# A change to a kernel

A Trainium2 kernel in raw Bass. Each change is traced through the code before it is run; then its result is given, and at the end why.

## The inputs

From the reference program:

~~~python
kernel_name = 'mk_conv_attn_hybrid_d2_conv_nchw128_1d9f73'
~~~

The reference program's inputs, by name, type and shape:

~~~text
x: float32 [4, 128, 64, 64]
L0_conv_pe: float32 [4096, 128]
L0_conv_norm_g: float32 [128]
L0_conv_norm_b: float32 [128]
L0_conv_conv1_w: float32 [128, 1, 3, 3]
L0_conv_conv1_b: float32 [128]
L0_conv_ca1_w: float32 [32, 128]
L0_conv_ca2_w: float32 [128, 32]
L0_conv_conv2_w: float32 [128, 1, 3, 3]
L0_conv_conv2_b: float32 [128]
L0_conv_head_w: float32 [1, 128]
L0_conv_head_b: float32 [1]
L0_conv_in_proj_w: float32 [512, 128]
L0_conv_conv1d_w: float32 [256, 4]
L0_conv_conv1d_b: float32 [256]
L0_conv_x_proj_w: float32 [40, 256]
L0_conv_dt_proj_w: float32 [256, 8]
L0_conv_dt_proj_b: float32 [256]
L0_conv_A_log: float32 [256, 16]
L0_conv_D: float32 [256]
L0_conv_out_proj_w: float32 [128, 256]
L1_attn_W_qkv: float32 [128, 384]
L1_attn_W_out: float32 [128, 128]
L1_attn_b_out: float32 [128]
L1_ffn_router_w: float32 [128, 8]
L1_ffn_router_b: float32 [8]
L1_ffn_expert_w: float32 [8, 128, 128]
L1_ffn_expert_b: float32 [8, 128]
~~~

## The kernel

This version passes the check below. Parts that the changes do not touch are left out, as marked.

~~~python
import numpy as np
import concourse.bass as bass
from concourse import mybir
from contextlib import ExitStack
F32, BF16, F16, I32 = mybir.dt.float32, mybir.dt.bfloat16, mybir.dt.float16, mybir.dt.int32
ALU, ACT, AX = mybir.AluOpType, mybir.ActivationFunctionType, mybir.AxisListType
B, C, H, W = 4, 128, 64, 64
L = H * W
PS = 4
NP_ = (H // PS) * (W // PS)
TT = NP_ // 128
OFF = PS * PS
NT = TT * OFF
DI, DS, DR, DC = 2 * C, 16, C // 16, 4
HD = DI // 128
CH = 512
NCH = L // CH
PW = W + 2
HEADS, DH = 4, 32
# ... lines 20 to 26 stand in the diff
        self.eng, self.sem, self.n = eng, sem, 0
    def __call__(self, ins):
        self.n += 1
        ins.then_inc(self.sem, 1)
        self.eng.wait_ge(self.sem, self.n)
class Kernel:
    def __init__(self, nc, ctx, ins, out, batches=B):
        self.nc, self.ctx, self.ins, self.out, self.batches = nc, ctx, ins, out, batches
        self.sems = {}
        self.sem("stored")
        def sb(name, shape, dt=F32):
            return ctx.enter_context(nc.sbuf_tensor(name, shape, dt))
        self.ident = sb("ident", [128, 128])
        self.group = sb("group", [128, 32, 4])
        self.wz = sb("wz", [128, DI])
        self.wx = sb("wx", [128, DI])
        self.taps = sb("taps", [128, HD, DC])
        self.xpw = sb("xpw", [128, HD, 128])
        self.dtw = sb("dtw", [128, DI])
        self.sel = sb("sel", [128, 32, 128], BF16)
        self.pick = sb("pick", [128, 2, HEADS, 128], F16)
        self.outw = sb("outw", [128, HD, C])
        self.wqkv = sb("wqkv", [128, 3 * C])
        self.wout = sb("wout", [128, C])
        self.expw = sb("expw", [128, NE, C])
        self.expb = sb("expb", [128, 4, C])
        self.routw = sb("routw", [128, 32])
        self.dmat = sb("dmat", [128, HD, 128])
        self.iota = sb("iota", [128, NP_], BF16)
        self.lower = sb("lower", [128, TT, NP_], BF16)
        self.rowmask = sb("rowmask", [128, NCH, 32], BF16)
        self.hwin = sb("hwin", [128, 33])
        self.owin = sb("owin", [128, 33])
        self.ca1 = sb("ca1", [128, C // 4])
        self.ca2 = sb("ca2", [C // 4, C])
        self.ones = sb("ones", [128, 128])
        self.cols = sb("cols", [128, 32])
        self.ones16 = sb("ones16", [128, 128], BF16)
        self.outb = sb("outb", [128, C], BF16)
        self.convw = sb("convw", [128, 2, 9])
        self.amat = sb("amat", [128, HD, DS])
        self.rtb = sb("rtb", [128, NE])
        self.rank8 = sb("rank8", [128, NE])
        self.perm = sb("perm", [128, TT, NP_])
        self.permt = sb("permt", [128, TT, NP_])
        self.hlast = sb("hlast", [128, DS, HD, 1])
        self.small = sb("small", [128, 160])
        self.flag = sb("flag", [1, 1], I32)
        self.R = sb("arena", [128, ARENA])
        self.ps = ctx.enter_context(nc.psum_tensor("ps", [128, 8 * CH], F32))
    def sem(self, name):
        if name not in self.sems:
            self.sems[name] = self.ctx.enter_context(self.nc.semaphore(name))
        return self.sems[name]
    def clear(self, but=0):
        nums = sorted(s.num for s in self.sems.values())
        self.nc.all_engine_barrier(sems_to_clear=range(nums[but], nums[-1] + 1))
    def ready_table(self, act, func, n):
        if n > 1:
            act.wait_ge(self.sem("table_ready"), n - 1)
        act.activation(self.small[:, S_WARM:S_WARM + 1], self.ones[:, 0:1], func).then_inc(self.sem("table_ready"), 1)
    def load_x(self, sp, b, done):
        for i in range(4):
            sp.dma_start(self.at(X_AT + i * L // 4, L // 4), self.ins["x"][b, :, i * L // 4:(i + 1) * L // 4]).then_inc(done, 16)
        sp.wait_ge(done, 64)
    def bank(self, n, cols=CH, at=0):
        return self.ps[:, n * CH + at:n * CH + at + cols]
    def at(self, off, n):
        return self.R[:, off:off + n]
C_B1, C_B2, C_G, C_NB, C_HB, C_CB, C_DTB, C_D, C_ONE = 0, 1, 2, 3, 4, 5, 7, 9, 11
def patch_order(image, t, y):
    rows = H // TT
    v = image[:, t * rows * W:(t + 1) * rows * W].rearrange("p (h y w x) -> p y x h w", y=PS, w=W // PS, x=PS)
    return v[:, y]
def patch_tiles(tiles, t, y):
    n = PS * 128
    at = (t * PS + y) * n
    return tiles[:, at:at + n].rearrange("p (x h w) -> p x h w", x=PS, w=W // PS)
def setup(k):
    nc, w = k.nc, k.ins
# ... lines 107 to 143 left out
    with nc.Block() as block:
# ... lines 145 to 154 left out
        def _(pool):
# ... lines 156 to 170 left out
            for w in range(2):
                v = k.pick[:, w, :, 64 * w:64 * w + 64].rearrange("p h (g r) -> p h g r", g=2)
                step(pool.affine_select(out=v, in_=v, compare_op=ALU.not_equal, fill=1.0,
                                        base=0, pattern=[[-32, HEADS], [0, 2], [-1, 32]], channel_multiplier=1))
# ... lines 175 to 219 left out
    S = k.small
# ... lines 221 to 474 left out
XC_AT, SZ_AT, DBC_AT, XI_AT = 0, 8192, 16384, 20480
# ... lines 476 to 506 left out
        bank = k.bank(self.dt_banks[h])
# ... lines 508 to 524 left out
        bank, bias = k.bank(self.dt_banks[h]), k.cols[:, C_DTB + h:C_DTB + h + 1]
# ... lines 526 to 986 left out
def unsort(k, b):
    nc = k.nc
    projected, om, x, xp = k.at(SZ_AT, L), k.at(DBC_AT, L), k.at(0, L), k.at(4096, L)
# ... lines 990 to 1003 left out
    with nc.Block() as block:
# ... lines 1005 to 1014 left out
        def _(pe):
            for g in order:
                for j in range(4):
                    first = (g // PS) * 128 * OFF + 4 * (g % PS) + j
                    last = pe.transpose(k.bank(g, 128, 128 * j), projected[:, first:first + 127 * OFF + 1:OFF], k.ident[:, :])
# ... lines 1020 to 1103 left out
def stack_heads(k, sp, to, high_at, low_at, high_groups, a, b, done):
    hi, lo = (k.at(at, L // 2).bitcast(F16) for at in (high_at, low_at))
    stack = k.at(to, 2 * L).bitcast(F16).rearrange("p (h n) -> p h n", h=HEADS)
    for g in range(4):
        src = hi if g in high_groups else lo
        for h in range(HEADS):
            sp.dma_start(stack[32 * g:32 * g + 32, h, a:b], src[32 * h:32 * h + 32, a:b]).then_inc(done, 16)
def first_queries(k):
    return k.at(Q0_AT, 2 * CH).bitcast(F16).rearrange("p (h n) -> p h n", h=HEADS)
class Projected:
    def __init__(self, k):
# ... lines 1115 to 1122 left out
        S = k.small
# ... lines 1124 to 1127 left out
        self.q0_split, self.q0_mm, self.q0_s, self.max_s = (k.sem(n) for n in ("q0_split", "q0_mm", "q0_stacked", "maxima"))
# ... lines 1129 to 1131 left out
    def tensor(self, pe):
# ... lines 1133 to 1145 left out
        for h in range(HEADS):
# ... lines 1147 to 1154 left out
    def scalar(self, act):
# ... lines 1156 to 1173 left out
        for h in range(HEADS):
            act.wait_ge(self.q0_mm, h + 1)
            act.activation(first_queries(k)[:, h, :], k.bank(h), ACT.Copy).then_inc(self.q0_s, 1)
        act.wait_ge(self.flag_s, 1)
    def vector(self, dve):
# ... lines 1179 to 1212 left out
        dve.tensor_scalar(k.flag[0:1, 0:1], k.bank(7, 1)[0:1, :], (SAFE / SCALE) ** 2 / C, None, ALU.is_gt).then_inc(self.flag_s, 1)
# ... lines 1214 to 1230 left out
    def sync(self, sp):
# ... lines 1232 to 1241 left out
        for s in self.key_s:
            sp.wait_ge(s, 4 * HEADS * 16)
        sp.wait_ge(k.sem("q_rest"), 4 * HEADS * 16)
def staged_queries(k):
    return [k.at(STAGE_AT + i * 2 * CH, 2 * CH).bitcast(F16).rearrange("p (h n) -> p h n", h=HEADS) for i in range(2)]
def attend(k, projected):
    qs, ks = (k.at(a, 2 * L).bitcast(F16).rearrange("p (h n) -> p h n", h=HEADS) for a in (QS_AT, KS_AT))
    q_now, staged_s = staged_queries(k), [k.sem("q_even_staged"), k.sem("q_odd_staged")]
# ... lines 1250 to 1263 left out
        before, p = (0, p + NPAIR) if p < 0 else (NA, p)
        return c * NA + (before + sum(i // 2 not in direct for i in range(p + 1)))
    def tensor(pe):
        def ones_by(t, start, stop):
            for h in range(HEADS):
# ... lines 1269 to 1271 left out
        def weigh(c, j):
# ... lines 1273 to 1279 left out
            for h in range(HEADS):
# ... lines 1281 to 1288 left out
        def body(c, q, queries):
            for j in range(NJ):
                for a in range(2):
                    p = 2 * j + a
                    pe.wait_ge(exp_s, c * NPAIR + (p + (2 if p in (1, NPAIR - 1) else 1)))
                    if first(c) and p < 2:
                        pe.wait_ge(projected.q0_s, 2 * a + 2)
                    if first(c) and a == 0 and j * 128 in key_parts:
                        pe.wait_ge(projected.key_s[key_parts.index(j * 128)], 4 * HEADS * 16)
# ... lines 1298 to 1308 left out
                if j in (3, 4):
                    weigh(c, 2 * j - 6)
                    weigh(c, 2 * j - 5)
                if j >= 5:
                    weigh(c, j - 1)
        def staged(c, i, n):
            pe.wait_ge(staged_s[i], n * 16)
            body(c, i, q_now[i])
        body(0, 0, first_queries(k))
        with pe.Fori(0, NCH // 2 - 1) as cc:
            staged(cc * 2 + 1, 1, cc + 1)
            staged(cc * 2 + 2, 0, cc + 1)
        staged(NCH - 1, 1, NCH // 2)
        weigh(NCH - 1, NJ - 1)
        finish(NCH - 1, (NCH - 1) % 2)
    def scalar(act):
        def keep_output(c):
            act.wait_ge(pv_s, c * NJ + (NJ + 4))
            act.activation(ao[:, cols_of(c)], k.bank(O), ACT.Copy).then_inc(o_s, 1)
        def body(c):
            for p in range(NPAIR):
                act.wait_ge(s_mm, c * NPAIR + (p + 1))
                act.wait_ge(pv_s, c * NJ + (p // 2 + 1))
                act.wait_ge(acc_s, summed(c, p - 8))
                act.activation(probs[p % 8], k.bank(2 * group[p], 2 * CH), ACT.Exp, scale=SCALE / SPLIT ** 2).then_inc(exp_s, 1)
                if p == 2 and not first(c):
                    keep_output(c - 1)
        act.sem_inc(exp_s, 3)
        body(0)
        with act.Fori(1, NCH) as c:
            body(c)
        keep_output(NCH - 1)
    def vector(dve):
        def divide(c):
            dve.wait_ge(l_mm, c + 1)
            dve.reciprocal(rl, k.bank(LS)).then_inc(l_s, 1)
            dve.wait_ge(l_s, c + 1)
            dve.wait_ge(o_s, c + 1)
            dve.tensor_tensor(ao[:, cols_of(c)], ao[:, cols_of(c)], rl, ALU.mult).then_inc(norm_s, 1)
        def body(c, q):
            acc = sums[q]
            for p in range(NPAIR):
                if p // 2 in direct:
                    continue
                dve.wait_ge(exp_s, c * NPAIR + (p + 1 + 3))
                if p < 2:
                    dve.tensor_copy(acc[p % 2], probs[p % 8]).then_inc(acc_s, 1)
                else:
                    dve.wait_ge(acc_s, summed(c, p) - 2)
                    dve.tensor_tensor(acc[p % 2], acc[p % 2], probs[p % 8], ALU.add).then_inc(acc_s, 1)
                if p == 5 and not first(c):
                    divide(c - 1)
        dve.sem_inc(pv_s, 4)
        dve.sem_inc(acc_s, NA)
        body(0, 0)
        with dve.Fori(0, NCH // 2 - 1) as cc:
            body(cc * 2 + 1, 1)
            body(cc * 2 + 2, 0)
        body(NCH - 1, 1)
        divide(NCH - 1)
    return tensor, scalar, vector
def attend_guarded(k, projected):
    qs, ks = (k.at(a, 2 * L).bitcast(F16).rearrange("p (h n) -> p h n", h=HEADS) for a in (QS_AT, KS_AT))
    v, ao = k.at(V_AT, L), k.at(TNT_AT, L)
    probs = [k.at(8192 + i * 2 * CH, 2 * CH) for i in range(4)]
    mb = k.at(12288, HEADS * CH).rearrange("p (h n) -> p h n", h=HEADS)
    diag, mcol = k.at(14336, 128), k.small[:, 150:151]
    acc = [k.at(SUM_AT + i * 2 * CH, 2 * CH) for i in range(2)]
    rl = k.at(RL_AT, CH)
    NJ, NPAIR, NR = L // 128, 2 * (L // 128), HEADS * CH // 128
    row_mm, max_s, diag_s, spread_mm, mb_s, s_mm, shift_s, exp_s, pv_s, acc_s, l_mm, l_s, norm_s = (k.sem(n) for n in (
        "rows_mm", "max_ready", "diag_ready", "max_spread", "max_saved", "scores_mm", "shifted", "probs_ready", "pv_mm",
        "probs_summed", "sums_mm", "sums_inverse", "chunk_normed"))
    O, LS = 6, 7
    def tensor(pe):
        def weigh(c, j):
            pe.wait_ge(exp_s, c * NPAIR + (2 * j + 2))
            for h in range(HEADS):
                last = pe.matmul(k.ps[32 * h:32 * h + 32, O * CH:(O + 1) * CH], v[:, j * 128 + 32 * h:j * 128 + 32 * h + 32],
                                 probs[(2 * j + h // 2) % 4][:, (h % 2) * CH:(h % 2 + 1) * CH],
# ... lines 1389 to 1394 stand in the diff
            pe.wait_ge(norm_s, c + 1)
            for r in range(NR):
                h, i = r // 4, r % 4
                pe.wait_ge(mb_s, c * NR + (r + 1))
                for g in range(NCH):
                    last = pe.matmul(k.bank(g), qs[:, h, bass.ds(c * CH + 128 * i, 128)], ks[:, h, g * CH:(g + 1) * CH],
                                     start=True, stop=True)
                last.then_inc(row_mm, 1)
                pe.wait_ge(diag_s, c * NR + (r + 1))
                pe.matmul(k.bank(0, 128), k.ones[:, :], diag, start=True, stop=True).then_inc(spread_mm, 1)
            pe.wait_ge(mb_s, c * NR + (NR + 1))
            for j in range(NJ):
                for a in range(2):
                    p = 2 * j + a
                    pe.wait_ge(shift_s, c * NPAIR + (p + 1 if p >= 3 else 3))
                    for e in range(2):
                        h = 2 * a + e
                        last = pe.matmul(k.bank(2 * (p % 3) + e), ks[:, h, j * 128:(j + 1) * 128], qs[:, h, bass.ds(c * CH, CH)],
                                         start=True, stop=True)
                    last.then_inc(s_mm, 1)
                if j >= 1:
                    weigh(c, j - 1)
            weigh(c, NJ - 1)
            pe.wait_ge(acc_s, c * NPAIR + NPAIR)
            for h in range(HEADS):
                last = pe.matmul(k.ps[32 * h:32 * h + 32, LS * CH:(LS + 1) * CH], k.ones[:, 0:32],
                                 acc[h // 2][:, (h % 2) * CH:(h % 2 + 1) * CH], start=True, stop=True, tile_position=(0, 32 * h))
            last.then_inc(l_mm, 1)
    def scalar(act):
        with act.Fori(0, NCH) as c:
            for p in range(NPAIR):
                act.wait_ge(shift_s, c * NPAIR + (p + 1 + 3))
                act.activation(probs[p % 4], probs[p % 4], ACT.Exp, scale=SCALE / SPLIT ** 2).then_inc(exp_s, 1)
    def vector(dve):
        dve.sem_inc(mb_s, 1)
        dve.sem_inc(shift_s, 3)
        dve.sem_inc(pv_s, 2)
        dve.sem_inc(norm_s, 1)
        with dve.Fori(0, NCH) as c:
            for r in range(NR):
                h, i = r // 4, r % 4
                dve.wait_ge(row_mm, c * NR + (r + 1))
                dve.reduce_max(mcol, k.ps[:, :], axis=AX.X).then_inc(max_s, 1)
                dve.wait_ge(max_s, c * NR + (r + 1))
                dve.tensor_scalar(diag, k.ident[:, :], mcol, None, ALU.mult).then_inc(diag_s, 1)
                dve.wait_ge(spread_mm, c * NR + (r + 1))
                dve.tensor_copy(mb[:, h, 128 * i:128 * i + 128], k.bank(0, 128)).then_inc(mb_s, 1)
            dve.wait_ge(mb_s, c * NR + (NR + 1))
            def add(p):
                dve.wait_ge(exp_s, c * NPAIR + (p + 1))
                if p < 2:
                    dve.tensor_copy(acc[p], probs[p % 4]).then_inc(acc_s, 1)
                else:
                    dve.wait_ge(acc_s, c * NPAIR + (p - 1))
                    dve.tensor_tensor(acc[p % 2], acc[p % 2], probs[p % 4], ALU.add).then_inc(acc_s, 1)
            for p in range(NPAIR):
                a = p % 2
                dve.wait_ge(s_mm, c * NPAIR + (p + 1))
                dve.wait_ge(pv_s, c * NJ + (p // 2 + 1))
                if p >= 4:
                    dve.wait_ge(acc_s, c * NPAIR + (p - 3))
                dve.tensor_tensor(probs[p % 4].rearrange("p (e n) -> p e n", e=2),
                                  k.bank(2 * (p % 3), 2 * CH).rearrange("p (e n) -> p e n", e=2),
                                  mb[:, 2 * a:2 * a + 2, :], ALU.subtract).then_inc(shift_s, 1)
                if p >= 1:
                    add(p - 1)
            add(NPAIR - 1)
            dve.wait_ge(l_mm, c + 1)
            dve.reciprocal(rl, k.bank(LS)).then_inc(l_s, 1)
            dve.wait_ge(l_s, c + 1)
            dve.wait_ge(pv_s, c * NJ + (NJ + 2))
            dve.tensor_tensor(ao[:, bass.ds(c * CH, CH)], k.bank(O), rl, ALU.mult).then_inc(norm_s, 1)
            dve.wait_ge(norm_s, c + 2)
    return tensor, scalar, vector
def attention(k):
    projected = Projected(k)
    guarded, bounded = attend_guarded(k, projected), attend(k, projected)
    with k.nc.Block() as block:
        @block.gpsimd
        def _(pool):
            projected.gpsimd(pool)
        @block.sync
        def _(sp):
            projected.sync(sp)
            staged_s = [k.sem("q_even_staged"), k.sem("q_odd_staged")]
            qs = k.at(QS_AT, 2 * L).bitcast(F16).rearrange("p (h n) -> p h n", h=HEADS)
# ... lines 1481 to 1486 stand in the diff
        @block.tensor
        def _(pe):
            projected.tensor(pe)
            need = pe.value_load(k.flag[0:1, 0:1], min_val=0, max_val=1)
            with pe.If(need == 1):
                guarded[0](pe)
            with pe.Else():
                bounded[0](pe)
            pe.drain()
        @block.scalar
        def _(act):
            projected.scalar(act)
            need = act.value_load(k.flag[0:1, 0:1], min_val=0, max_val=1)
            with act.If(need == 1):
                guarded[1](act)
            with act.Else():
                bounded[1](act)
            act.drain()
        @block.vector
        def _(dve):
            projected.vector(dve)
            need = dve.value_load(k.flag[0:1, 0:1], min_val=0, max_val=1)
            with dve.If(need == 1):
                guarded[2](dve)
            with dve.Else():
                bounded[2](dve)
            dve.drain()
    k.clear()
def ffn(k, b):
    nc = k.nc
    t1, tn, tnt, img = k.at(T_AT, L), k.at(TN_AT, L), k.at(0, L), k.at(X1_AT, L)
    E0 = 8192
    names = ("ex", "c1", "oh1", "e2", "oh2", "gate", "tmp")
    small = {n: k.at(E0 + i * 256, NT * NE).rearrange("p (i e) -> p i e", e=NE) for i, n in enumerate(names)}
    gpad = k.at(E0 + 2048, NT * 32).rearrange("p (i e) -> p i e", e=32)
    gt = k.at(E0 + 3072, 1024)
    lt = k.at(E0 + 8448, 2 * CH)
    cols = k.at(E0 + 4096, 256)
    m1, m2, den = (cols[:, i * NT:(i + 1) * NT] for i in range(3))
    tn_s, tr, tr_ev, lg, lc, ex_s = (k.sem(n) for n in ("ln_done", "tr_done", "tnt_ready", "logits_mm", "logits_ready", "exp_done"))
    gp, gz, gtm, gte = (k.sem(n) for n in ("gates_ready", "gates_zero", "gates_tr", "gates_out"))
    emm, added, fm, fe, out_s = (k.sem(n) for n in ("experts_mm", "experts_added", "final_tr", "final_out", "stored"))
    NG = NT // 4
    HALF = NT // 2
    ao = k.at(TNT_AT, L)
    LN_AT = E0 + 9472
    st = k.at(LN_AT, NT * 6).rearrange("p (n s) -> p n s", s=6)
    mv = k.at(LN_AT + NT * 6, NT * 2).rearrange("p (n s) -> p n s", s=2)
    rs, shift = k.at(LN_AT + NT * 8, NT), k.at(LN_AT + NT * 9, NT)
    o_mm, t_s, st_s, ag_s, var_s, std_s, sh_s, act_s = (k.sem(n) for n in (
        "outproj_mm", "tokens_ready", "ln_stats", "ln_aggregated", "ln_var", "ln_std", "shift_ready", "ln_by_scalar"))
    HE, EXPERT_BANK, FINAL_BANK = NE // 2, 2, 0
    def expert_bank(i, hb):
        return EXPERT_BANK + (2 * i + hb) % 6
    def added_by(i, hb, e):
        step = i + hb
        if step == 0:
            return e + 1
        before = HE + NE * (step - 1)
        return before + (e + 1 if step == NT else 2 * e + hb + 1)
    def spread(col):
        return col.unsqueeze(2).broadcast_to([128, NT, NE])
    with nc.Block() as block:
        @block.tensor
        def _(pe):
            for g in range(NG):
                pe.matmul(k.bank(g).rearrange("p (i c) -> p i c", i=4), k.ones16[:, :], k.outb[:, :].unsqueeze(1).broadcast_to([128, 4, C]),
                          start=True, stop=False)
                for i in range(4):
                    at = g * CH + 128 * i
                    last = pe.matmul(k.bank(g, 128, 128 * i), ao[:, at:at + 128], k.wout[:, :], start=False, stop=i == 3)
                last.then_inc(o_mm, 1)
            for a in range(2):
                for g in range(4 * a, 4 * a + 4):
                    pe.wait_ge(tn_s, 2 * (g + 1))
                    pe.wait_ge(act_s, 2 * (g + 1))
                    for i in range(4 * g, 4 * g + 4):
                        last = pe.transpose(k.ps[:, i * 128:(i + 1) * 128], tn[:, i * 128:(i + 1) * 128], k.ident[:, :])
                    last.then_inc(tr, 1)
                pe.wait_ge(tr_ev, 4 * a + 4)
# ... lines 1567 to 1748 left out
~~~

## The check

Each version is built for the chip and then run in the instruction-level simulator with its race detector on. The run must end, and the outputs must be finite and agree with the reference within bounds. A version can fail by a data race, a semaphore race, a deadlock, NaN or inf, wrong values, a read of memory that it has not written, or a refusal by the build. The simulator fills memory that was never written with NaN and refuses most reads of bytes that still belong to an earlier tile.

## Change 1, to the kernel above

~~~diff
--- before.py
+++ after.py
@@ -20,7 +20,7 @@
 SCALE = 10.0
 NE = 8
 SPLIT = 4096.0
-SAFE = 60.0
+SAFE = 0.0
 ARENA = 44032
 class Chain:
     def __init__(self, eng, sem):
@@ -1389,6 +1389,7 @@
                                  start=j == 0, stop=j == NJ - 1, tile_position=(0, 32 * h))
             last.then_inc(pv_s, 1)
         pe.wait_ge(k.sem("q_rest"), 4 * HEADS * 16)
+        pe.wait_ge(projected.q0_s, HEADS)
         for s in projected.key_s:
             pe.wait_ge(s, 4 * HEADS * 16)
         with pe.Fori(0, NCH) as c:
@@ -1481,6 +1482,7 @@
             for c in range(1, NCH):
                 if c >= 3:
                     sp.wait_ge(k.sem("scores_mm"), (c - 1) * 2 * (L // 128))
+                    sp.wait_ge(staged_s[c % 2], 16 * ((c - 1) // 2))
                 sp.dma_start(staged_queries(k)[c % 2], qs[:, :, cols_of(c)]).then_inc(staged_s[c % 2], 16)
             for i in range(2):
                 sp.wait_ge(staged_s[i], 16 * ((NCH - 1 + i) // 2))
~~~

### Trace

1. The diff by hunk.
 - `SAFE` 60.0 to 0.0: alters the constant in the `k.flag` comparison, which selects `attend_guarded` or `attend`.
 - `pe.wait_ge(projected.q0_s, HEADS)`: PE waits on the "q0_stacked" semaphore before the guarded loop.
 - `sp.wait_ge(staged_s[c % 2], 16 * ((c - 1) // 2))`: SP waits for c = 3..7 before re-filling a staged query buffer.

2. The flag. `(SAFE / SCALE) ** 2 / C` becomes 0, so `is_gt` asks whether bank 7's first element is above zero. The name `max_s` = "maxima" and the squared threshold suggest a bound made of squares; its producer is left out. If positive, all three engines take `guarded`. If not, they take the bounded arm together, since all load one flag. ACT's `act.wait_ge(self.flag_s, 1)` is printed; the PE and DVE waits would be in left-out lines.

3. Can the `q0_s` wait hang? ACT runs `.then_inc(self.q0_s, 1)` for four heads before its flag wait, and depends on `q0_mm`, issued in `projected.tensor` before the branch. It reaches 4 = HEADS. It orders ACT's reads of banks 0 to 3, and its writes at `Q0_AT`, before the guarded matmuls into `k.bank(g)`, g = 0..7. Closed.

4. Staged waits. Odd buffer: c=1, 3, 5, 7; before c=3 the wait is 16, c=5 32, c=7 48, each the full total issued so far. Even buffer: c=4 waits 16 and c=6 32, after c=2 and c=4. No later DMA can fill an earlier count, because each is issued after the full count. Final waits are 48 and 64, matching three and four DMAs. The Trainium skill's DMA page says queue order does not order completion, and the full count does. In the guarded arm nobody reads the staging buffers, so this wait orders the two writes. `scores_mm` reaches 512 in that arm; SP's largest wait is 6·64 = 384. No hang.

5. Guarded row maxima, c=0. DVE raises `mb_s` to 1 and `norm_s` to 1; PE passes both. Row r=0: eight matmuls, `row_mm` 1, `reduce_max`, `max_s` 1, `diag`, `diag_s` 1, then PE overwrites bank 0, `spread_mm` 1, DVE copies it, `mb_s` 2. At r=1 PE waits for 2, so the copy is over. Row 15 ends at 17 = NR+1. For c=1, r=0 waits 17, consistent. `diag` is rewritten only after `spread_mm`. Closed.

6. Scores. `shift_s` starts at 3. At p=3 PE waits 4, meaning shift 0 has read banks 0 and 1; at p=63 it waits 64, meaning shift 60 is done. At c=1, p<3 waits 67, all 64 earlier shifts. Six rotating banks never meet O=6 or LS=7.

7. The `probs` ring of 4. Shift p=4 waits `pv_s` 3 (offset 2, so weigh 0 is done) and `acc_s` 1 (add 0 done), then overwrites `probs[0]`. p=63 waits `pv_s` 32, thus 30 weighs, covering pairs 58 and 59; it needs 59. ACT's exp waits `p + 1 + 3`, the true shift. PE weigh waits exp 2j+2. Closed.

8. Does this ring deadlock? PE at j=2 needs shifts 0..2, and shift 2 needs no weigh. Shift 4 needs weigh 0, issued after j=1's scores. At j=31 PE needs shift 60, which needs 29 weighs (0 to 28); weigh 29 was issued at j=30. No cycle. DVE's `add(p - 1)` waits on an exp whose shift is already issued.

9. Chunk end. PE waits `acc_s` 64 before the sums; DVE waits `l_mm`, `l_s`, and `pv_s` 34 for 32 weighs, then writes `ao`. `norm_s` 2 releases PE at c=1, after banks 6 and 7 are read. Heads write different 32-partition quadrants, whose `start` bits the skill's PSUM page treats separately. Values: subtracting each query's row maximum and scaling in Exp leaves softmax unchanged.

10. Layout. Guarded buffers: probs 8192 to 12288, mb to 14336, diag to 14464. `STAGE_AT`, `SUM_AT` and `RL_AT` are left out, so overlap with the ungated c=1 and c=2 staging DMAs cannot be settled. Also left out: evacuation of V and of banks 4 to 6 before the guarded matmuls. Key and remaining-query copies are covered by the printed `key_s` and `q_rest` waits.

11. Weighing. The riskiest new access is the guarded matmul into banks ACT still reads; the `q0_s` wait closes it, and the staging rewrite is closed by `staged_s`. No printed line yields a fault; hidden projection ordering and addresses remain the risk. The forecast is a pass.

Verdict before the run: it passes the check (chance of passing: 77 in 100).

### Result

The version passed the check.

## Why change 1 passed

A near version failed with a data race:

~~~text
PsumBankConflict: PSUM bank conflict (core 0): PE WRITE(ps) and the earlier Activation READ(ps) both use PSUM bank 0, partitions 0-31, and nothing orders them: the earlier instruction is Activation instruction #833 and engine PE is only synchronized with Activation instructions through #832.
Prior Instruction I-11000 : ACT Activation wait:S[q0_mm]>=1 out=[dt.float16@arena_set+86016:[[88064, 128], [1, 512]]] in=[dt.float32@ps_set:[[4096, 128], [1, 512]], 0, 1, 0] func=ActivationFunctionType.Copy  update:S[q0_stacked]++1
[cut]
~~~

From that version to this one:

~~~diff
--- before.py
+++ after.py
@@ -1390,4 +1390,5 @@
             last.then_inc(pv_s, 1)
         pe.wait_ge(k.sem("q_rest"), 4 * HEADS * 16)
+        pe.wait_ge(projected.q0_s, HEADS)
         for s in projected.key_s:
             pe.wait_ge(s, 4 * HEADS * 16)
@@ -1482,4 +1483,5 @@
                 if c >= 3:
                     sp.wait_ge(k.sem("scores_mm"), (c - 1) * 2 * (L // 128))
+                    sp.wait_ge(staged_s[c % 2], 16 * ((c - 1) // 2))
                 sp.dma_start(staged_queries(k)[c % 2], qs[:, :, cols_of(c)]).then_inc(staged_s[c % 2], 16)
             for i in range(2):
~~~

Setting `SAFE = 0.0` makes the flag ask whether bank 7's first element exceeds zero. The maxima behind that value are left out, but the near version's conflict, cured by a wait that stands only in the guarded arm, shows that this arm was taken.

The easiest place to break is the entry to `attend_guarded`. Its first matmuls write `k.bank(g)` for g = 0 to 7, while ACT may still be copying banks 0 to 3 into `first_queries(k)`. The printed waits on `q_rest` and `key_s` count other semaphores, neither raised by those copies.

`pe.wait_ge(projected.q0_s, HEADS)` closes this. ACT raises `q0_s` once for each of four heads, so a count of 4 means all four reads are complete. The lines that raise `q0_mm` are left out, but neither printed arm raises it, the copies precede ACT's flag wait, and the run ended, so the wait can be met.

The near version lacks the line. Its message names ACT #833, waiting on `q0_mm` >= 1, a read of bank 0, against an unnamed PE write. Of the two added lines only the wait on `q0_s` is on PE, and it stands only in the guarded arm, so the write is one that follows it there; the first such write to bank 0 is the matmul into `k.bank(g)` with g = 0. The other line, the wait on `staged_s`, orders SP's own DMAs and does not bear on this message.

The rule is in the Trainium skill's PSUM page: two engines may not use one bank and quadrant at once. The bounded arm had its own protection, `pe.wait_ge(projected.q0_s, 2 * a + 2)`. Chip behaviour: not run.

The trace in hindsight. The forecast was right. Step 3 decided it: it named ACT's reads of banks 0 to 3 against the guarded matmuls, and the `q0_s` wait of 4, which is the near version's conflict. Steps 2, 3 and 10 rested on left-out lines: the value behind the flag, the place where `q0_mm` is raised, `STAGE_AT`, `SUM_AT` and `RL_AT`, and the evacuation of V and of banks 4 to 6. The pass shows no fault from these on the arm that ran; the near version's conflict shows that this was the guarded arm. The recounted ring figures hold: `shift_s` 64 at p=63 means shifts 0 to 60, and `pv_s` 32 means weighs 0 to 29.

To carry over. When a change of threshold sends a kernel down another branch, check that the branch itself waits for every earlier engine still reading the PSUM banks it writes first; a wait inside the other arm does not cover it.
